# Score vectors from row-layout inputs by broadcast products, broadcast-stationary row matmuls, and a last block whose mask subtraction is split between two engines

A Trainium2 kernel in raw Bass, reviewed for correctness before it was run.

## The reference

~~~python
import numpy as np
import jax
import jax.numpy as jnp
def _softmax(x, axis=-1):
    return jax.nn.softmax(x, axis=axis)
def _gelu(x):
    return jax.nn.gelu(x, approximate=True)
def _silu(x):
    return jax.nn.silu(x)
def _sigmoid(x):
    return jax.nn.sigmoid(x)
def _layernorm(x, axis=-1, eps=1e-05):
    m = jnp.mean(x, axis=axis, keepdims=True)
    v = jnp.var(x, axis=axis, keepdims=True)
    return (x - m) / jnp.sqrt(v + eps)
def _scatter_add(tgt, idx, src, axis=0):
    return tgt.at[idx].add(src)
def _segment_sum(src, seg, n):
    return jax.ops.segment_sum(src, seg, n)
kernel_name = 'mk_adj_resnorm_d1_adj_r2_ec7791'
def setup_inputs(seed: int=0):
    np.random.seed(seed)
    _w = jnp.asarray
    def _rec_inputs():
        import jax
        import jax.numpy as jnp
        _gk = jax.random.key(seed)
        x = -9.806e-05 + 1 * jax.random.normal(jax.random.fold_in(_gk, 1), (4096, 64), jnp.float32)
        _a = jax.random.bernoulli(jax.random.fold_in(_gk, 2), 0.000488281, (4096, 4096))
        adj = _a.astype(jnp.int32)
        return (x, adj)
    x, adj = _rec_inputs()
    def _L0_gnn_setup():
        import jax, jax.numpy as jnp
        import numpy as np
        ALPHA = 0.2
        NEG_BIG = -9000000000000000.0
        key = jax.random.key(seed)
        k1, k2, k3, k4, k5 = jax.random.split(key, 5)
        N, M, F_in, F_out = (4096, 4096, 64, 64)
        item_embs = jax.random.normal(k1, (N, F_in), dtype=jnp.float32)
        entity_embs = jax.random.normal(k2, (M, F_in), dtype=jnp.float32)
        adj = jax.random.randint(k3, (N, M), 0, 2, dtype=jnp.int32)
        W = jax.random.normal(k4, (F_in, F_out), dtype=jnp.float32)
        a = jax.random.normal(k5, (2 * F_out, 1), dtype=jnp.float32)
        return {'item_embs': item_embs, 'entity_embs': entity_embs, 'adj': adj, 'W': W, 'a': a}
    _L0_gnn_all = _L0_gnn_setup()
    _L0_gnn_in = {k: v for k, v in _L0_gnn_all.items() if k in ('entity_embs', 'W', 'a')}
    del _L0_gnn_all
    return {'x': x, 'adj': adj, 'L0_gnn_entity_embs': _L0_gnn_in['entity_embs'], 'L0_gnn_W': _L0_gnn_in['W'], 'L0_gnn_a': _L0_gnn_in['a']}
def reference(x, adj, L0_gnn_entity_embs, L0_gnn_W, L0_gnn_a):
    import jax
    import jax.numpy as jnp
    def _L0_gnn_ref(item_embs, entity_embs, adj, W, a):
        import jax, jax.numpy as jnp
        import numpy as np
        ALPHA = 0.2
        NEG_BIG = -9000000000000000.0
        F_out = W.shape[1]
        Wh = item_embs @ W
        We = entity_embs @ W
        a1 = a[:F_out, 0]
        a2 = a[F_out:, 0]
        scores = (Wh @ a1)[:, None] + (We @ a2)[None, :]
        e = jnp.where(scores > 0, scores, ALPHA * scores)
        e = jnp.where(adj > 0, e, NEG_BIG)
        attention = jax.nn.softmax(e, axis=1)
        entity_emb_weighted = attention @ entity_embs
        h_prime = entity_emb_weighted + item_embs
        return jax.nn.elu(h_prime)
    x = _layernorm(x + _L0_gnn_ref(x, L0_gnn_entity_embs, adj, L0_gnn_W, L0_gnn_a), axis=-1)
    return x
_drawn_inputs = setup_inputs
def setup_inputs(seed=0):
    import zlib
    import numpy as np
    out = dict(_drawn_inputs(seed))
    spreads = {}
    factors = {}
    for name, (base, spread) in spreads.items():
        noise = np.random.default_rng([zlib.crc32(name.encode()), seed]).standard_normal(out[name].shape)
        drawn = base * np.exp(spread * noise) if base else spread * noise
        out[name] = jnp.asarray(drawn.astype(out[name].dtype))
    for name, factor in factors.items():
        out[name] = (out[name] * factor).astype(out[name].dtype)
    return out
~~~

## The kernel before

This version passed the check below.

~~~python
from contextlib import ExitStack
import concourse.bass as bass
from concourse import mybir
ALU = mybir.AluOpType
ACT = mybir.ActivationFunctionType
BF16 = mybir.dt.bfloat16
F32 = mybir.dt.float32
I32 = mybir.dt.int32
U16 = mybir.dt.uint16
AX_X = mybir.AxisListType.X
RMAX = bass.bass_isa.ReduceOp.max
P = 128
ALPHA = 0.2
EPS = 1e-5
WALL = 2.0 ** 90
LEVELS = 65000.0
WIDTHS = (512, 1024, 1024, 1024, 512)
def gat_layernorm(nc: bass.Bass, adj_t, x_t, x_rows, ent_t, ent_rows, w_t, a_cols, out):
    NJ, NI, F = 2 * ent_t.shape[1], 2 * x_t.shape[1], w_t.shape[0]
    WIDTH = WIDTHS
    BLOCKS, IB = len(WIDTH), max(WIDTH)
    START = [sum(WIDTH[:b]) for b in range(BLOCKS)]
    TILES = NJ // P
    PAIRS = TILES // 2
    CH = IB // P
    C_ALL = NI // P
    FE = F + 2
    BANK = 512
    BC = 4
    LAG = 4
    RING = PAIRS + LAG + 3
    AHEAD = 2
    PEEL = LAG + 8
    PR = 4
    with ExitStack() as ctx:
        def sb(name, shape, dt):
            return ctx.enter_context(nc.sbuf_tensor(name, shape, dt))
        def sem(name):
            return ctx.enter_context(nc.semaphore(name))
        aux = ctx.enter_context(nc.psum_tensor("aux", [P, 4 * BANK], F32))
        numer = [ctx.enter_context(nc.psum_tensor(f"numer{i}", [P, IB], F32)) for i in range(2)]
        adj_in = sb("adj_in", [P, 2, 2 * IB], I32)
        walls = sb("walls", [P, RING * 2 * IB], BF16)
        level = sb("level", [P, 2, IB], U16)
        top = sb("top", [P, 2, IB], U16)
        topf = sb("topf", [P, IB], F32)
        diag_a = topf[:, :].rearrange("p (c j) -> p c j", j=P)
        diag_b = sb("diag_b", [P, CH, P], F32)
        row_a = sb("row_a", [P, 2, IB], F32)
        row_b = sb("row_b", [P, 2, IB], F32)
        z = sb("z", [P, 4, IB], F32)
        masked = sb("masked", [P, 2, IB], F32)
        prob = sb("prob", [P, PR, IB], F32)
        ZR = 4
        ent = sb("ent", [P, TILES * FE], F32)
        ent3 = ent[:, :].rearrange("p (t f) -> p t f", f=FE)
        xr = sb("xr", [P, C_ALL, F], F32)
        numer_sb = diag_b[:, :, :].rearrange("p c j -> p (c j)")
        ident = sb("ident", [P, P], F32)
        ones = sb("ones", [P, P], F32)
        wt = sb("wt", [F, F], F32)
        ac = sb("ac", [F, 2], F32)
        wa = sb("wa", [P, 2], F32)
        s2 = sb("s2", [P, TILES], F32)
        s2_08 = sb("s2_08", [P, TILES], F32)
        s2_02 = sb("s2_02", [P, TILES], F32)
        s2_lev = sb("s2_lev", [P, TILES], F32)
        s1 = sb("s1", [P, C_ALL], F32)
        ext = sb("ext", [P, 2], F32)
        gext = sb("gext", [P, 2], F32)
        sc = sb("sc", [P, 4], F32)
        q = sb("q", [P, CH], F32)
        mu = sb("mu", [P, CH], F32)
        sm = sb("sm", [P, CH], F32)
        mx = sb("mx", [P, CH], F32)
        col_a = sb("col_a", [P, CH], F32)
        col_b = sb("col_b", [P, CH], F32)
        bare = sb("bare", [P, C_ALL], F32)
        ent_sum = sb("ent_sum", [P, FE], F32)
        uniform = sb("uniform", [P, CH, FE], F32)
        rden = sb("rden", [P, CH], F32)
        h = sb("h", [P, CH, F], F32)
        neg = sb("neg", [P, CH, F], F32)
        eneg = neg
        y = sb("y", [P, CH, F], F32)
        sq = neg
        mean = sb("mean", [P, CH], F32)
        var = sb("var", [P, CH], F32)
        rstd = sb("rstd", [P, CH], F32)
        wall_col = sb("wall_col", [P, 1], F32)
        half = sb("half", [P, CH], F32)
        yout = neg
        tview = walls[:, (RING - 4) * 2 * IB:RING * 2 * IB].bitcast(F32)
        entT = tview[:, 0:NJ // 2]
        xT = tview[:, NJ // 2:(NJ + NI) // 2]
        adj_loaded = [sem(f"adj_loaded{i}") for i in range(2)]
        w_loaded = sem("w_loaded")
        entT_loaded = sem("entT_loaded")
        xT_loaded = sem("xT_loaded")
        ent_loaded = sem("ent_loaded")
        ent_made = sem("ent_made")
        x_loaded = sem("x_loaded")
        out_stored = sem("out_stored")
        ones_made = sem("ones_made")
        ident_zero = sem("ident_zero")
        ident_made = sem("ident_made")
        pad_made = sem("pad_made")
        wall_made = sem("wall_made")
        half_made = sem("half_made")
        wa_mm = sem("wa_mm")
        wa_made = sem("wa_made")
        s2_mm = sem("s2_mm")
        s1_mm = sem("s1_mm")
        sum_mm = sem("sum_mm")
        setup = sem("setup")
        ext_made = sem("ext_made")
        gext_made = sem("gext_made")
        sum_made = sem("sum_made")
        walls_made = sem("walls_made")
        level_made = sem("level_made")
        top_made = sem("top_made")
        z_made = sem("z_made")
        masked_made = sem("masked_made")
        prob_made = sem("prob_made")
        prob_used = sem("prob_used")
        topf_made = sem("topf_made")
        topT_made = sem("topT_made")
        col = sem("col")
        diag_made = sem("diag_made")
        rows_mm = sem("rows_mm")
        rows_made = sem("rows_made")
        numer_copied = sem("numer_copied")
        numerT_made = sem("numerT_made")
        uniform_made = sem("uniform_made")
        fin = sem("fin")
        eneg_made = sem("eneg_made")
        sq_made = sem("sq_made")
        rstd_made = sem("rstd_made")
        COLS = 7
        FINS = 13
        NEG_AT, Y_AT, VAR_AT = 5, 10, 12
        def slot(b, v, t=0, n=2):
            s = ((PAIRS * b + v) % RING) * (2 * IB)
            return walls[:, bass.ds(s + t * WIDTH[b], n * WIDTH[b])]
        def score_cols(bank):
            return aux[:, bank * BANK:(bank + 2) * BANK].rearrange("p (h t) -> p h t", h=2)[:, :, 0:TILES // 2]
        def score_col(bank, t):
            return score_cols(bank)[:, t // (TILES // 2), t % (TILES // 2):t % (TILES // 2) + 1]
        def steps(eng, do):
            for k in range(BLOCKS + 2):
                for u in range(PEEL):
                    do(k, u)
                if k <= BLOCKS:
                    with eng.Fori(PEEL // 2, PAIRS // 2) as w:
                        do(k, w * 2)
                        do(k, w * 2 + 1, 1)
        def second(k, u, lag=LAG):
            early = isinstance(u, int) and u < lag
            b, v = (k - 2, u + PAIRS - lag) if early else (k - 1, u - lag)
            return (b, v) if 0 <= b < BLOCKS else None
        block = ctx.enter_context(nc.Block())
        @block.sync
        def _(sp):
            sp.dma_start(wt[:, :], w_t).then_inc(w_loaded, 16)
            sp.dma_start(ac[:, :], a_cols).then_inc(w_loaded, 16)
            sp.dma_start(entT[:, :], ent_t).then_inc(entT_loaded, 16)
            def load(k, u, odd):
                if not (k == 0 and isinstance(u, int) and u < 2):
                    sp.wait_ge(walls_made, PAIRS * k + u - 1)
                w = WIDTH[k]
                src = adj_t[NJ * START[k]:NJ * (START[k] + w)].rearrange("(v p m) -> v p m", p=P, m=2 * w)
                src = src[bass.ds(u, 1)].rearrange("v p m -> (v p) m")
                sp.dma_start(adj_in[:, odd, 0:2 * w], src).then_inc(adj_loaded[odd], 16)
            load(0, 0, 0)
            load(0, 1, 1)
            sp.dma_start(xT[:, :], x_t).then_inc(xT_loaded, 16)
            load(0, 2, 0)
            load(0, 3, 1)
            sp.dma_start(xr[:, 0:TILES, :], ent_rows).then_inc(ent_loaded, 16)
            for k in range(BLOCKS + 2):
                if k < BLOCKS:
                    with sp.Fori(2 if k == 0 else 0, 3 * PAIRS // 8) as w:
                        load(k, w * 2, 0)
                        load(k, w * 2 + 1, 1)
                if k == 1:
                    sp.wait_ge(ent_made, 1)
                    sp.dma_start(xr[:, :, :], x_rows).then_inc(x_loaded, 16)
                if k >= 2:
                    b = k - 2
                    sp.wait_ge(fin, FINS * (b + 1))
                    here = slice(START[b] // P, (START[b] + WIDTH[b]) // P)
                    sp.dma_start(out[:, here, :], yout[:, 0:WIDTH[b] // P, :]).then_inc(out_stored, 16)
                if k < BLOCKS:
                    with sp.Fori(3 * PAIRS // 8, PAIRS // 2) as w:
                        load(k, w * 2, 0)
                        load(k, w * 2 + 1, 1)
            sp.wait_ge(out_stored, 16 * BLOCKS)
        @block.scalar
        def _(act):
            def step(k, u, odd=None):
                odd = u % 2 if odd is None and isinstance(u, int) else (odd or 0)
                g = PAIRS * k + u
                if 1 <= k <= BLOCKS and isinstance(u, int) and u == AHEAD + 3:
                    w = WIDTH[k - 1]
                    act.wait_ge(rows_mm, k)
                    nc.scalar.copy(row_a[:, (k - 1) % 2, 0:w], aux[:, 0:w]).then_inc(rows_made, 1)
                    nc.scalar.copy(row_b[:, (k - 1) % 2, 0:w], aux[:, IB:IB + w]).then_inc(rows_made, 1)
                if k >= 2 and isinstance(u, int):
                    b = k - 2
                    w, ch = WIDTH[b], WIDTH[b] // P
                    if u == LAG + AHEAD + 2:
                        act.wait_ge(prob_used, TILES * (b + 1))
                        if b >= 1:
                            act.wait_ge(numerT_made, b)
                        nc.scalar.copy(numer_sb[0:FE, 0:w], numer[b % 2][0:FE, 0:w]).then_inc(numer_copied, 1)
                    if u == LAG + AHEAD + 3:
                        act.wait_ge(fin, FINS * b + NEG_AT)
                        nc.scalar.activation(eneg[:, 0:ch, :], neg[:, 0:ch, :], ACT.Exp).then_inc(eneg_made, 1)
                    if u == LAG + AHEAD + 4:
                        act.wait_ge(fin, FINS * b + Y_AT)
                        nc.scalar.activation(sq[:, 0:ch, :], y[:, 0:ch, :], ACT.Square).then_inc(sq_made, 1)
                if k < BLOCKS:
                    act.wait_ge(adj_loaded[odd], 16 * (PAIRS // 2 * k + 1) + 8 * (u - odd))
                    if k >= 2 or (k == 1 and not (isinstance(u, int) and u < RING - PAIRS)):
                        act.wait_ge(masked_made, 2 * (g - RING + 1))
                    nc.scalar.activation(slot(k, u), adj_in[:, odd, 0:2 * WIDTH[k]], ACT.Relu,
                                         bias=wall_col[:, :], scale=-WALL).then_inc(walls_made, 1)
                if second(k, u, LAG + AHEAD):
                    b, v = second(k, u, LAG + AHEAD)
                    place = 2 * ((odd + LAG + AHEAD) % 2)
                    for t in range(2):
                        n = TILES * b + 2 * v + t
                        act.wait_ge(masked_made, n + 1)
                        if not (b == 0 and isinstance(v, int) and v < PR // 2):
                            act.wait_ge(prob_used, n + 1 - PR)
                        nc.scalar.activation(prob[:, place + t, 0:WIDTH[b]], masked[:, t, 0:WIDTH[b]], ACT.Exp,
                                             bias=s2_02[:, bass.ds(2 * v + t, 1)]).then_inc(prob_made, 1)
                if k == 0 and isinstance(u, int) and u == PEEL - 1:
                    act.wait_ge(s1_mm, 1)
            act.wait_ge(wall_made, 1)
            steps(act, step)
        @block.gpsimd
        def _(pool):
            nc.gpsimd.memset(ident[:, :], 0.0).then_inc(ident_zero, 1)
            pool.wait_ge(ident_zero, 1)
            nc.gpsimd.affine_select(out=ident[:, :], in_=ident[:, :], compare_op=ALU.not_equal, fill=1.0, base=0,
                                    pattern=[[-1, P]], channel_multiplier=1).then_inc(ident_made, 1)
            nc.gpsimd.memset(ent3[:, :, F:FE], 1.0).then_inc(pad_made, 1)
            nc.gpsimd.memset(half[:, :], -0.5).then_inc(half_made, 1)
            pool.wait_ge(ext_made, 2)
            nc.gpsimd.partition_all_reduce(gext[:, :], ext[:, :], P, RMAX).then_inc(gext_made, 1)
            pool.wait_ge(ent_loaded, 16)
            nc.gpsimd.tensor_copy(ent3[:, :, 0:F], xr[:, 0:TILES, :]).then_inc(ent_made, 1)
            def step(k, u, odd=None):
                odd = u % 2 if odd is None and isinstance(u, int) else (odd or 0)
                if k >= 2 and isinstance(u, int) and u == LAG:
                    b = k - 2
                    pool.wait_ge(sum_made, 1)
                    pool.wait_ge(col, COLS * (b + 1))
                    ch, c0 = WIDTH[b] // P, START[b] // P
                    nc.gpsimd.tensor_tensor(uniform[:, 0:ch, :],
                                            bare[:, c0:c0 + ch].unsqueeze(2).to_broadcast([P, ch, FE]),
                                            ent_sum[:, :].unsqueeze(1).to_broadcast([P, ch, FE]),
                                            ALU.mult).then_inc(uniform_made, 1)
                if k >= 2 and isinstance(u, int) and u == LAG + 5:
                    b = k - 2
                    pool.wait_ge(fin, FINS * b + VAR_AT)
                    ch = WIDTH[b] // P
                    nc.gpsimd.tensor_tensor(rstd[:, 0:ch], var[:, 0:ch], half[:, 0:ch], ALU.pow).then_inc(rstd_made, 1)
                if second(k, u):
                    b, v = second(k, u)
                    for t in range(2):
                        n = TILES * b + 2 * v + t
                        pool.wait_ge(z_made, n + 1)
                        if not (b == 0 and isinstance(v, int) and v == 0):
                            pool.wait_ge(prob_made, n - 1)
                        nc.gpsimd.tensor_tensor(masked[:, t, 0:WIDTH[b]], z[:, 2 * ((odd + LAG) % 2) + t, 0:WIDTH[b]],
                                                slot(b, v, t, 1),
                                                ALU.subtract).then_inc(masked_made, 1)
            steps(pool, step)
        @block.vector
        def _(dve):
            n_setup = [0]
            def link(ins):
                n_setup[0] += 1
                ins.then_inc(setup, 1)
                dve.wait_ge(setup, n_setup[0])
            nc.vector.memset(wall_col[:, :], WALL).then_inc(wall_made, 1)
            nc.vector.memset(ones[:, :], 1.0).then_inc(ones_made, 1)
            dve.wait_ge(wa_mm, 1)
            nc.vector.tensor_copy(wa[:, :], aux[:, BANK:BANK + 2]).then_inc(wa_made, 1)
            dve.wait_ge(s2_mm, 1)
            link(nc.vector.tensor_copy(s2[:, :].rearrange("p (h t) -> p h t", h=2), score_cols(0)))
            nc.vector.tensor_reduce(ext[:, 0:1], s2[:, :], AX_X, ALU.max).then_inc(ext_made, 1)
            link(nc.vector.tensor_scalar(s2_lev[:, :], s2[:, :], -1.0, None, ALU.mult))
            nc.vector.tensor_reduce(ext[:, 1:2], s2_lev[:, :], AX_X, ALU.max).then_inc(ext_made, 1)
            nc.vector.tensor_scalar(s2_08[:, :], s2[:, :], 1.0 - ALPHA, None, ALU.mult)
            link(nc.vector.tensor_scalar(s2_02[:, :], s2[:, :], ALPHA, None, ALU.mult))
            dve.wait_ge(gext_made, 1)
            link(nc.vector.tensor_tensor(sc[:, 0:1], gext[:, 0:1], gext[:, 1:2], ALU.add))
            link(nc.vector.tensor_scalar(sc[:, 1:2], sc[:, 0:1], 1e-6, 1.0 / LEVELS, ALU.max, ALU.mult))
            link(nc.vector.reciprocal(sc[:, 2:3], sc[:, 1:2]))
            link(nc.vector.tensor_scalar(s2_lev[:, :], s2[:, :], gext[:, 1:2], sc[:, 2:3], ALU.add, ALU.mult))
            link(nc.vector.tensor_scalar(s2_lev[:, :], s2_lev[:, :], 1.0, None, ALU.add))
            def top_ends(b):
                dve.wait_ge(top_made, (PAIRS - 1) * (b + 1))
                if b >= 1:
                    dve.wait_ge(rows_mm, b)
                w = WIDTH[b]
                nc.vector.tensor_tensor(topf[:, 0:w], top[:, 0, 0:w], top[:, 1, 0:w], ALU.max).then_inc(topf_made, 1)
            def columns(b):
                n = [COLS * b]
                def chain(ins):
                    n[0] += 1
                    ins.then_inc(col, 1)
                    dve.wait_ge(col, n[0])
                ch, c0 = WIDTH[b] // P, START[b] // P
                here = slice(c0, c0 + ch)
                dve.wait_ge(topT_made, b + 1)
                chain(nc.vector.tensor_reduce(q[:, 0:ch], aux[:, 0:WIDTH[b]].rearrange("p (c j) -> p c j", j=P), AX_X, ALU.max))
                chain(nc.vector.tensor_scalar(bare[:, here], q[:, 0:ch], 0.0, None, ALU.is_equal))
                chain(nc.vector.tensor_scalar(mu[:, 0:ch], q[:, 0:ch], sc[:, 1:2], gext[:, 1:2], ALU.mult, ALU.subtract))
                chain(nc.vector.tensor_tensor(sm[:, 0:ch], mu[:, 0:ch], s1[:, here], ALU.add))
                chain(nc.vector.scalar_tensor_tensor(out=mx[:, 0:ch], in0=sm[:, 0:ch], scalar=ALPHA, in1=sm[:, 0:ch],
                                                     op0=ALU.mult, op1=ALU.max))
                chain(nc.vector.tensor_tensor(col_a[:, 0:ch], s1[:, here], mx[:, 0:ch], ALU.subtract))
                chain(nc.vector.scalar_tensor_tensor(out=col_b[:, 0:ch], in0=s1[:, here], scalar=ALPHA, in1=mx[:, 0:ch],
                                                     op0=ALU.mult, op1=ALU.subtract))
                if b == 0:
                    dve.wait_ge(ident_made, 1)
                for d, c in ((diag_a, col_a), (diag_b, col_b)):
                    nc.vector.tensor_tensor(d[:, 0:ch, :], ident[:, :].unsqueeze(1).to_broadcast([P, ch, P]),
                                            c[:, 0:ch].unsqueeze(2).to_broadcast([P, ch, P]),
                                            ALU.mult).then_inc(diag_made, 1)
            def finish(b, part):
                n = [FINS * b + {0: 0, 1: NEG_AT, 2: Y_AT, 3: VAR_AT}[part]]
                def chain(ins, hold=True):
                    n[0] += 1
                    ins.then_inc(fin, 1)
                    if hold:
                        dve.wait_ge(fin, n[0])
                ch, c0 = WIDTH[b] // P, START[b] // P
                wide = [P, ch, F]
                xs = xr[:, c0:c0 + ch, :]
                if part == 0:
                    dve.wait_ge(numerT_made, b + 1)
                    dve.wait_ge(uniform_made, b + 1)
                    banks, per = ch // BC, BC * FE
                    tr = aux[:, 0:banks * BANK].rearrange("p (a r) -> p a r", r=BANK)[:, :, 0:per]
                    uni = uniform[:, 0:ch, :].rearrange("p (a c) f -> p a (c f)", a=banks)
                    chain(nc.vector.tensor_tensor(uni, tr, uni, ALU.add))
                    chain(nc.vector.reciprocal(rden[:, 0:ch].unsqueeze(2), uniform[:, 0:ch, F:F + 1]))
                    chain(nc.vector.tensor_tensor(h[:, 0:ch, :], uniform[:, 0:ch, 0:F], rden[:, 0:ch].unsqueeze(2).to_broadcast(wide),
                                                  ALU.mult))
                    if b == 0:
                        dve.wait_ge(x_loaded, 16)
                    chain(nc.vector.tensor_tensor(h[:, 0:ch, :], h[:, 0:ch, :], xs, ALU.add))
                    if b >= 1:
                        dve.wait_ge(out_stored, 16 * b)
                    chain(nc.vector.tensor_scalar(neg[:, 0:ch, :], h[:, 0:ch, :], 0.0, None, ALU.min), hold=False)
                if part == 1:
                    dve.wait_ge(eneg_made, b + 1)
                    chain(nc.vector.scalar_tensor_tensor(out=h[:, 0:ch, :], in0=h[:, 0:ch, :], scalar=0.0, in1=eneg[:, 0:ch, :],
                                                         op0=ALU.max, op1=ALU.add))
                    chain(nc.vector.scalar_tensor_tensor(out=h[:, 0:ch, :], in0=h[:, 0:ch, :], scalar=-1.0, in1=xs,
                                                         op0=ALU.add, op1=ALU.add))
                    chain(nc.vector.tensor_reduce(mean[:, 0:ch], h[:, 0:ch, :], AX_X, ALU.add))
                    chain(nc.vector.tensor_scalar(mean[:, 0:ch], mean[:, 0:ch], 1.0 / F, None, ALU.mult))
                    chain(nc.vector.tensor_tensor(y[:, 0:ch, :], h[:, 0:ch, :], mean[:, 0:ch].unsqueeze(2).to_broadcast(wide),
                                                  ALU.subtract), hold=False)
                if part == 2:
                    dve.wait_ge(sq_made, b + 1)
                    chain(nc.vector.tensor_reduce(var[:, 0:ch], sq[:, 0:ch, :], AX_X, ALU.add))
                    chain(nc.vector.tensor_scalar(var[:, 0:ch], var[:, 0:ch], 1.0 / F, EPS, ALU.mult, ALU.add), hold=False)
                if part == 3:
                    dve.wait_ge(rstd_made, b + 1)
                    chain(nc.vector.tensor_tensor(yout[:, 0:ch, :], y[:, 0:ch, :],
                                                  rstd[:, 0:ch].unsqueeze(2).to_broadcast(wide), ALU.mult), hold=False)
            def step(k, u, odd=None):
                g = PAIRS * k + u
                fixed = isinstance(u, int)
                odd = u % 2 if odd is None and fixed else (odd or 0)
                if 1 <= k <= BLOCKS and fixed and u == 0:
                    top_ends(k - 1)
                if k < BLOCKS:
                    dve.wait_ge(walls_made, g + 1)
                    first = fixed and u == 0
                    dst = top if first else level
                    if first and k >= 1:
                        dve.wait_ge(topf_made, k)
                    if not first and not (k == 0 and fixed and u == 1):
                        dve.wait_ge(top_made, (PAIRS - 1) * k + u - 1)
                    for t in range(2):
                        nc.vector.tensor_scalar(dst[:, t, 0:WIDTH[k]], slot(k, u, t, 1), 0.0, s2_lev[:, bass.ds(2 * u + t, 1)],
                                                ALU.is_equal, ALU.mult).then_inc(level_made, 1)
                sec = second(k, u)
                for t in range(2):
                    if sec:
                        b, v = sec
                        n = TILES * b + 2 * v + t
                        if fixed and v == 0 and t == 0:
                            dve.wait_ge(rows_made, 2 * (b + 1))
                        if not (b == 0 and fixed and v < ZR // 2):
                            dve.wait_ge(masked_made, n + 1 - ZR)
                        nc.vector.scalar_tensor_tensor(out=z[:, 2 * ((odd + LAG) % 2) + t, 0:WIDTH[b]],
                                                       in0=row_a[:, b % 2, 0:WIDTH[b]],
                                                       scalar=s2_08[:, bass.ds(2 * v + t, 1)], in1=row_b[:, b % 2, 0:WIDTH[b]],
                                                       op0=ALU.add, op1=ALU.max).then_inc(z_made, 1)
                    if t == 0 and k < BLOCKS and not first:
                        dve.wait_ge(level_made, 2 * (g + 1))
                        now = top[:, :, 0:WIDTH[k]]
                        nc.vector.tensor_tensor(now, now, level[:, :, 0:WIDTH[k]],
                                                ALU.max).then_inc(top_made, 1)
                if 1 <= k <= BLOCKS and fixed and u == 1:
                    columns(k - 1)
                if k >= 2 and fixed and LAG + 2 <= u <= LAG + 5:
                    finish(k - 2, u - LAG - 2)
                if k == 0 and fixed and u == PEEL - 1:
                    dve.wait_ge(s1_mm, 1)
                    link(nc.vector.tensor_copy(s1[:, :].rearrange("p (h t) -> p h t", h=2), score_cols(2)))
                    dve.wait_ge(sum_mm, 1)
                    nc.vector.tensor_copy(ent_sum[:, :], numer[1][:, 0:FE]).then_inc(sum_made, 1)
            steps(dve, step)
        @block.tensor
        def _(pe):
            pe.wait_ge(w_loaded, 32)
            nc.tensor.matmul(aux[0:F, BANK:BANK + 2], wt[:, :], ac[:, :], start=True, stop=True)
            nc.tensor.matmul(aux[F:P, BANK:BANK + 2], wt[:, :], ac[:, :], start=True, stop=True).then_inc(wa_mm, 1)
            pe.wait_ge(wa_made, 1)
            pe.wait_ge(entT_loaded, 16)
            for t in (t + h * TILES // 2 for t in range(TILES // 2) for h in range(2)):
                lo, at = F * (t // (TILES // 2)), t % (TILES // 2) * P
                mm = nc.tensor.matmul(score_col(0, t), entT[lo:lo + F, at:at + P], wa[lo:lo + F, 1:2],
                                      start=True, stop=True)
            mm.then_inc(s2_mm, 1)
            pe.wait_ge(xT_loaded, 16)
            for t in (t + h * C_ALL // 2 for t in range(C_ALL // 2) for h in range(2)):
                lo, at = F * (t // (C_ALL // 2)), t % (C_ALL // 2) * P
                mm = nc.tensor.matmul(score_col(2, t), xT[lo:lo + F, at:at + P], wa[lo:lo + F, 0:1],
                                      start=True, stop=True)
            mm.then_inc(s1_mm, 1)
            pe.wait_ge(ent_made, 1)
            pe.wait_ge(pad_made, 1)
            pe.wait_ge(ones_made, 1)
            for t in range(TILES):
                mm = nc.tensor.matmul(numer[1][:, 0:FE], ones[:, :], ent3[:, t, :],
                                      start=(t == 0), stop=(t == TILES - 1))
            mm.then_inc(sum_mm, 1)
            pe.wait_ge(ident_made, 1)
            def step(k, u, odd=None):
                fixed = isinstance(u, int)
                odd = u % 2 if odd is None and fixed else (odd or 0)
                if 1 <= k <= BLOCKS and fixed and u == 0:
                    b = k - 1
                    pe.wait_ge(topf_made, b + 1)
                    if b == 0:
                        pe.wait_ge(sum_made, 1)
                    if b >= 2:
                        pe.wait_ge(fin, FINS * (b - 2) + 1)
                    for c in range(WIDTH[b] // P):
                        mm = nc.tensor.transpose(aux[:, c * P:(c + 1) * P], topf[:, c * P:(c + 1) * P], ident[:, :])
                    mm.then_inc(topT_made, 1)
                if 1 <= k <= BLOCKS and fixed and u == 1:
                    b = k - 1
                    pe.wait_ge(diag_made, 2 * (b + 1))
                    for r, d in enumerate((diag_a, diag_b)):
                        dflat = d[:, :, :].rearrange("p c j -> p (c j)")
                        for i in range(WIDTH[b] // BANK):
                            mm = nc.tensor.matmul(aux[:, r * IB + i * BANK:r * IB + (i + 1) * BANK], ones[:, :],
                                                  dflat[:, i * BANK:(i + 1) * BANK], start=True, stop=True)
                    mm.then_inc(rows_mm, 1)
                if k >= 2 and fixed and u == LAG + 1:
                    b = k - 2
                    pe.wait_ge(numer_copied, b + 1)
                    if k <= BLOCKS:
                        pe.wait_ge(rows_made, 2 * k)
                    if b >= 1:
                        pe.wait_ge(fin, FINS * (b - 1) + 1)
                    for c in range(WIDTH[b] // P):
                        at = c // BC * BANK + c % BC * FE
                        mm = nc.tensor.transpose(aux[:, at:at + FE], numer_sb[0:FE, c * P:(c + 1) * P],
                                                 ident[0:FE, 0:FE])
                    mm.then_inc(numerT_made, 1)
                if second(k, u):
                    b, v = second(k, u)
                    first = fixed and v == 0
                    last = fixed and v == PAIRS - 1
                    for t in range(2):
                        pe.wait_ge(prob_made, TILES * b + 2 * v + t + 1)
                        if first and t == 0 and b >= 2:
                            pe.wait_ge(numer_copied, b - 1)
                        for i in range(WIDTH[b] // BANK):
                            mm = nc.tensor.matmul(numer[b % 2][0:FE, i * BANK:(i + 1) * BANK],
                                                  ent[:, bass.ds((2 * v + t) * FE, FE)],
                                                  prob[:, 2 * ((odd + LAG) % 2) + t, i * BANK:(i + 1) * BANK],
                                                  start=first and t == 0, stop=last and t == 1)
                        mm.then_inc(prob_used, 1)
            for k in range(BLOCKS + 2):
                for u in range(PAIRS if k <= BLOCKS else PEEL):
                    step(k, u)
def kernel(x, adj, L0_gnn_entity_embs, L0_gnn_W, L0_gnn_a):
    import numpy as np
    import concourse.bacc as bacc
    from concourse.bass_utils import run_bass_kernel_spmd
    x, adj, ent, w, a = (np.asarray(v) for v in (x, adj, L0_gnn_entity_embs, L0_gnn_W, L0_gnn_a))
    n_i, n_j = adj.shape
    f = w.shape[1]
    pairs = n_j // 256
    cut = [sum(WIDTHS[:b]) for b in range(len(WIDTHS) + 1)]
    assert cut[-1] == n_i
    arrays = {
        "adj_t": np.concatenate([adj[lo:hi].reshape(hi - lo, pairs, 2, 128).transpose(1, 3, 2, 0).reshape(-1)
                                 for lo, hi in zip(cut, cut[1:])]),
        "x_t": x.reshape(2, n_i // 2, f).transpose(0, 2, 1).reshape(2 * f, n_i // 2),
        "x_rows": x.reshape(n_i // 128, 128, f).transpose(1, 0, 2),
        "ent_t": ent.reshape(2, n_j // 2, f).transpose(0, 2, 1).reshape(2 * f, n_j // 2),
        "ent_rows": ent.reshape(n_j // 128, 128, f).transpose(1, 0, 2),
        "w_t": w.T,
        "a_cols": a.reshape(2, f).T,
    }
    arrays = {k: np.ascontiguousarray(v) for k, v in arrays.items()}
    nc = bacc.Bacc("TRN2", target_bir_lowering=False, num_devices=1)
    args = {k: nc.dram_tensor(k, v.shape, mybir.dt.from_np(v.dtype), kind="ExternalInput").ap()
            for k, v in arrays.items()}
    out = nc.dram_tensor("out", (128, n_i // 128, f), F32, kind="ExternalOutput").ap()
    gat_layernorm(nc, out=out, **args)
    r = run_bass_kernel_spmd(nc, [arrays], core_ids=[0])
    return r.results[0]["out"].transpose(1, 0, 2).reshape(n_i, f)
~~~

## The change

The change drops the transposed copies of `x` and the entities. It broadcasts `W·a` to every partition with two small matmuls and forms `s1` and `s2` as row-wise products and sums. Setup operands are parked in `prob`, `z` and `masked` before those buffers are needed. The diagonal tiles behind `row_a` and `row_b` give way to matmuls with a broadcast column as stationary operand and `ident` as moving operand. In the last block the vector engine takes one of every four mask subtractions from GpSimd, and the copy of `ent_sum` moves from setup into block 1.

~~~diff
--- before.py
+++ after.py
@@ -14,10 +14,11 @@
 EPS = 1e-5
 WALL = 2.0 ** 90
 LEVELS = 65000.0
 WIDTHS = (512, 1024, 1024, 1024, 512)
-def gat_layernorm(nc: bass.Bass, adj_t, x_t, x_rows, ent_t, ent_rows, w_t, a_cols, out):
-    NJ, NI, F = 2 * ent_t.shape[1], 2 * x_t.shape[1], w_t.shape[0]
+def gat_layernorm(nc: bass.Bass, adj_t, x_rows, ent_rows, w_t, a_cols, out):
+    F = w_t.shape[0]
+    NJ, NI = P * ent_rows.shape[1], P * x_rows.shape[1]
     WIDTH = WIDTHS
     BLOCKS, IB = len(WIDTH), max(WIDTH)
     START = [sum(WIDTH[:b]) for b in range(BLOCKS)]
     TILES = NJ // P
@@ -43,10 +44,8 @@
         walls = sb("walls", [P, RING * 2 * IB], BF16)
         level = sb("level", [P, 2, IB], U16)
         top = sb("top", [P, 2, IB], U16)
         topf = sb("topf", [P, IB], F32)
-        diag_a = topf[:, :].rearrange("p (c j) -> p c j", j=P)
-        diag_b = sb("diag_b", [P, CH, P], F32)
         row_a = sb("row_a", [P, 2, IB], F32)
         row_b = sb("row_b", [P, 2, IB], F32)
         z = sb("z", [P, 4, IB], F32)
         masked = sb("masked", [P, 2, IB], F32)
@@ -54,14 +53,14 @@
         ZR = 4
         ent = sb("ent", [P, TILES * FE], F32)
         ent3 = ent[:, :].rearrange("p (t f) -> p t f", f=FE)
         xr = sb("xr", [P, C_ALL, F], F32)
-        numer_sb = diag_b[:, :, :].rearrange("p c j -> p (c j)")
+        numer_sb = sb("numer_sb", [P, IB], F32)
         ident = sb("ident", [P, P], F32)
         ones = sb("ones", [P, P], F32)
         wt = sb("wt", [F, F], F32)
         ac = sb("ac", [F, 2], F32)
-        wa = sb("wa", [P, 2], F32)
+        wa = sb("wa", [P, 2, F], F32)
         s2 = sb("s2", [P, TILES], F32)
         s2_08 = sb("s2_08", [P, TILES], F32)
         s2_02 = sb("s2_02", [P, TILES], F32)
         s2_lev = sb("s2_lev", [P, TILES], F32)
@@ -89,17 +88,18 @@
         rstd = sb("rstd", [P, CH], F32)
         wall_col = sb("wall_col", [P, 1], F32)
         half = sb("half", [P, CH], F32)
         yout = neg
-        tview = walls[:, (RING - 4) * 2 * IB:RING * 2 * IB].bitcast(F32)
-        entT = tview[:, 0:NJ // 2]
-        xT = tview[:, NJ // 2:(NJ + NI) // 2]
+        ent_in = prob[:, 0:2, :].rearrange("p t i -> p (t i)")[:, 0:TILES * F].rearrange("p (t f) -> p t f", f=F)
+        ent_wa = z[:, 0:2, :].rearrange("p t i -> p (t i)")[:, 0:TILES * F].rearrange("p (t f) -> p t f", f=F)
+        x_wa = masked[:, :, :].rearrange("p t i -> p (t i)")[:, 0:C_ALL * F].rearrange("p (t f) -> p t f", f=F)
         adj_loaded = [sem(f"adj_loaded{i}") for i in range(2)]
         w_loaded = sem("w_loaded")
-        entT_loaded = sem("entT_loaded")
-        xT_loaded = sem("xT_loaded")
         ent_loaded = sem("ent_loaded")
         ent_made = sem("ent_made")
+        x_wa_made = sem("x_wa_made")
+        s1_made = sem("s1_made")
+        dve_masked = sem("dve_masked")
         x_loaded = sem("x_loaded")
         out_stored = sem("out_stored")
         ones_made = sem("ones_made")
         ident_zero = sem("ident_zero")
@@ -108,10 +108,8 @@
         wall_made = sem("wall_made")
         half_made = sem("half_made")
         wa_mm = sem("wa_mm")
         wa_made = sem("wa_made")
-        s2_mm = sem("s2_mm")
-        s1_mm = sem("s1_mm")
         sum_mm = sem("sum_mm")
         setup = sem("setup")
         ext_made = sem("ext_made")
         gext_made = sem("gext_made")
@@ -125,9 +123,8 @@
         prob_used = sem("prob_used")
         topf_made = sem("topf_made")
         topT_made = sem("topT_made")
         col = sem("col")
-        diag_made = sem("diag_made")
         rows_mm = sem("rows_mm")
         rows_made = sem("rows_made")
         numer_copied = sem("numer_copied")
         numerT_made = sem("numerT_made")
@@ -141,12 +138,19 @@
         NEG_AT, Y_AT, VAR_AT = 5, 10, 12
         def slot(b, v, t=0, n=2):
             s = ((PAIRS * b + v) % RING) * (2 * IB)
             return walls[:, bass.ds(s + t * WIDTH[b], n * WIDTH[b])]
-        def score_cols(bank):
-            return aux[:, bank * BANK:(bank + 2) * BANK].rearrange("p (h t) -> p h t", h=2)[:, :, 0:TILES // 2]
-        def score_col(bank, t):
-            return score_cols(bank)[:, t // (TILES // 2), t % (TILES // 2):t % (TILES // 2) + 1]
+        def masked_ready(eng, b, v, t, odd):
+            if b < BLOCKS - 1:
+                eng.wait_ge(masked_made, TILES * b + 2 * v + t + 1)
+                return
+            twos = (v - odd) // 2
+            if odd and t:
+                eng.wait_ge(dve_masked, twos + 1)
+            else:
+                eng.wait_ge(masked_made, TILES * b + twos * 3 + 2 * odd + t + 1)
+        def dves_own(b, t, odd):
+            return b == BLOCKS - 1 and odd == 1 and t == 1
         def steps(eng, do):
             for k in range(BLOCKS + 2):
                 for u in range(PEEL):
                     do(k, u)
@@ -162,9 +166,9 @@
         @block.sync
         def _(sp):
             sp.dma_start(wt[:, :], w_t).then_inc(w_loaded, 16)
             sp.dma_start(ac[:, :], a_cols).then_inc(w_loaded, 16)
-            sp.dma_start(entT[:, :], ent_t).then_inc(entT_loaded, 16)
+            sp.dma_start(ent_in, ent_rows).then_inc(ent_loaded, 16)
             def load(k, u, odd):
                 if not (k == 0 and isinstance(u, int) and u < 2):
                     sp.wait_ge(walls_made, PAIRS * k + u - 1)
                 w = WIDTH[k]
@@ -172,20 +176,16 @@
                 src = src[bass.ds(u, 1)].rearrange("v p m -> (v p) m")
                 sp.dma_start(adj_in[:, odd, 0:2 * w], src).then_inc(adj_loaded[odd], 16)
             load(0, 0, 0)
             load(0, 1, 1)
-            sp.dma_start(xT[:, :], x_t).then_inc(xT_loaded, 16)
             load(0, 2, 0)
             load(0, 3, 1)
-            sp.dma_start(xr[:, 0:TILES, :], ent_rows).then_inc(ent_loaded, 16)
+            sp.dma_start(xr[:, :, :], x_rows).then_inc(x_loaded, 16)
             for k in range(BLOCKS + 2):
                 if k < BLOCKS:
                     with sp.Fori(2 if k == 0 else 0, 3 * PAIRS // 8) as w:
                         load(k, w * 2, 0)
                         load(k, w * 2 + 1, 1)
-                if k == 1:
-                    sp.wait_ge(ent_made, 1)
-                    sp.dma_start(xr[:, :, :], x_rows).then_inc(x_loaded, 16)
                 if k >= 2:
                     b = k - 2
                     sp.wait_ge(fin, FINS * (b + 1))
                     here = slice(START[b] // P, (START[b] + WIDTH[b]) // P)
@@ -229,15 +229,15 @@
                     b, v = second(k, u, LAG + AHEAD)
                     place = 2 * ((odd + LAG + AHEAD) % 2)
                     for t in range(2):
                         n = TILES * b + 2 * v + t
-                        act.wait_ge(masked_made, n + 1)
+                        masked_ready(act, b, v, t, (odd + LAG + AHEAD) % 2)
+                        if b == 0 and isinstance(v, int) and v == 0:
+                            act.wait_ge(ent_made, 1)
                         if not (b == 0 and isinstance(v, int) and v < PR // 2):
                             act.wait_ge(prob_used, n + 1 - PR)
                         nc.scalar.activation(prob[:, place + t, 0:WIDTH[b]], masked[:, t, 0:WIDTH[b]], ACT.Exp,
                                              bias=s2_02[:, bass.ds(2 * v + t, 1)]).then_inc(prob_made, 1)
-                if k == 0 and isinstance(u, int) and u == PEEL - 1:
-                    act.wait_ge(s1_mm, 1)
             act.wait_ge(wall_made, 1)
             steps(act, step)
         @block.gpsimd
         def _(pool):
@@ -248,10 +248,12 @@
             nc.gpsimd.memset(ent3[:, :, F:FE], 1.0).then_inc(pad_made, 1)
             nc.gpsimd.memset(half[:, :], -0.5).then_inc(half_made, 1)
             pool.wait_ge(ext_made, 2)
             nc.gpsimd.partition_all_reduce(gext[:, :], ext[:, :], P, RMAX).then_inc(gext_made, 1)
-            pool.wait_ge(ent_loaded, 16)
-            nc.gpsimd.tensor_copy(ent3[:, :, 0:F], xr[:, 0:TILES, :]).then_inc(ent_made, 1)
+            nc.gpsimd.tensor_copy(ent3[:, :, 0:F], ent_in).then_inc(ent_made, 1)
+            pool.wait_ge(x_loaded, 16)
+            nc.gpsimd.tensor_tensor(x_wa, xr[:, :, :], wa[:, 0, :].unsqueeze(1).to_broadcast([P, C_ALL, F]),
+                                    ALU.mult).then_inc(x_wa_made, 1)
             def step(k, u, odd=None):
                 odd = u % 2 if odd is None and isinstance(u, int) else (odd or 0)
                 if k >= 2 and isinstance(u, int) and u == LAG:
                     b = k - 2
@@ -270,9 +272,13 @@
                 if second(k, u):
                     b, v = second(k, u)
                     for t in range(2):
                         n = TILES * b + 2 * v + t
+                        if dves_own(b, t, (odd + LAG) % 2):
+                            continue
                         pool.wait_ge(z_made, n + 1)
+                        if b == 0 and isinstance(v, int) and v == 0:
+                            pool.wait_ge(s1_made, 1)
                         if not (b == 0 and isinstance(v, int) and v == 0):
                             pool.wait_ge(prob_made, n - 1)
                         nc.gpsimd.tensor_tensor(masked[:, t, 0:WIDTH[b]], z[:, 2 * ((odd + LAG) % 2) + t, 0:WIDTH[b]],
                                                 slot(b, v, t, 1),
@@ -287,11 +293,14 @@
                 dve.wait_ge(setup, n_setup[0])
             nc.vector.memset(wall_col[:, :], WALL).then_inc(wall_made, 1)
             nc.vector.memset(ones[:, :], 1.0).then_inc(ones_made, 1)
             dve.wait_ge(wa_mm, 1)
-            nc.vector.tensor_copy(wa[:, :], aux[:, BANK:BANK + 2]).then_inc(wa_made, 1)
-            dve.wait_ge(s2_mm, 1)
-            link(nc.vector.tensor_copy(s2[:, :].rearrange("p (h t) -> p h t", h=2), score_cols(0)))
+            nc.vector.tensor_copy(wa[:, :, :].rearrange("p s f -> p (s f)"), aux[:, 0:2 * F]).then_inc(wa_made, 1)
+            dve.wait_ge(ent_loaded, 16)
+            dve.wait_ge(wa_made, 1)
+            link(nc.vector.tensor_tensor(ent_wa, ent_in, wa[:, 1, :].unsqueeze(1).to_broadcast([P, TILES, F]),
+                                         ALU.mult))
+            link(nc.vector.tensor_reduce(s2[:, :], ent_wa, AX_X, ALU.add))
             nc.vector.tensor_reduce(ext[:, 0:1], s2[:, :], AX_X, ALU.max).then_inc(ext_made, 1)
             link(nc.vector.tensor_scalar(s2_lev[:, :], s2[:, :], -1.0, None, ALU.mult))
             nc.vector.tensor_reduce(ext[:, 1:2], s2_lev[:, :], AX_X, ALU.max).then_inc(ext_made, 1)
             nc.vector.tensor_scalar(s2_08[:, :], s2[:, :], 1.0 - ALPHA, None, ALU.mult)
@@ -316,8 +325,12 @@
                     dve.wait_ge(col, n[0])
                 ch, c0 = WIDTH[b] // P, START[b] // P
                 here = slice(c0, c0 + ch)
                 dve.wait_ge(topT_made, b + 1)
+                if b == 0:
+                    dve.wait_ge(s1_made, 1)
+                else:
+                    dve.wait_ge(rows_mm, b)
                 chain(nc.vector.tensor_reduce(q[:, 0:ch], aux[:, 0:WIDTH[b]].rearrange("p (c j) -> p c j", j=P), AX_X, ALU.max))
                 chain(nc.vector.tensor_scalar(bare[:, here], q[:, 0:ch], 0.0, None, ALU.is_equal))
                 chain(nc.vector.tensor_scalar(mu[:, 0:ch], q[:, 0:ch], sc[:, 1:2], gext[:, 1:2], ALU.mult, ALU.subtract))
                 chain(nc.vector.tensor_tensor(sm[:, 0:ch], mu[:, 0:ch], s1[:, here], ALU.add))
@@ -325,14 +338,8 @@
                                                      op0=ALU.mult, op1=ALU.max))
                 chain(nc.vector.tensor_tensor(col_a[:, 0:ch], s1[:, here], mx[:, 0:ch], ALU.subtract))
                 chain(nc.vector.scalar_tensor_tensor(out=col_b[:, 0:ch], in0=s1[:, here], scalar=ALPHA, in1=mx[:, 0:ch],
                                                      op0=ALU.mult, op1=ALU.subtract))
-                if b == 0:
-                    dve.wait_ge(ident_made, 1)
-                for d, c in ((diag_a, col_a), (diag_b, col_b)):
-                    nc.vector.tensor_tensor(d[:, 0:ch, :], ident[:, :].unsqueeze(1).to_broadcast([P, ch, P]),
-                                            c[:, 0:ch].unsqueeze(2).to_broadcast([P, ch, P]),
-                                            ALU.mult).then_inc(diag_made, 1)
             def finish(b, part):
                 n = [FINS * b + {0: 0, 1: NEG_AT, 2: Y_AT, 3: VAR_AT}[part]]
                 def chain(ins, hold=True):
                     n[0] += 1
@@ -399,14 +406,23 @@
                         b, v = sec
                         n = TILES * b + 2 * v + t
                         if fixed and v == 0 and t == 0:
                             dve.wait_ge(rows_made, 2 * (b + 1))
-                        if not (b == 0 and fixed and v < ZR // 2):
+                        mine = (odd + LAG) % 2
+                        if b == BLOCKS - 1 and not (fixed and v < ZR // 2):
+                            masked_ready(dve, b, v - ZR // 2, t, mine)
+                        elif not (b == 0 and fixed and v < ZR // 2):
                             dve.wait_ge(masked_made, n + 1 - ZR)
                         nc.vector.scalar_tensor_tensor(out=z[:, 2 * ((odd + LAG) % 2) + t, 0:WIDTH[b]],
                                                        in0=row_a[:, b % 2, 0:WIDTH[b]],
                                                        scalar=s2_08[:, bass.ds(2 * v + t, 1)], in1=row_b[:, b % 2, 0:WIDTH[b]],
                                                        op0=ALU.add, op1=ALU.max).then_inc(z_made, 1)
+                        if dves_own(b, t, mine):
+                            w = WIDTH[b]
+                            dve.wait_ge(z_made, n + 1)
+                            dve.wait_ge(prob_made, n - 1)
+                            nc.vector.tensor_tensor(masked[:, t, 0:w], z[:, 2 * mine + t, 0:w], slot(b, v, t, 1),
+                                                    ALU.subtract).then_inc(dve_masked, 1)
                     if t == 0 and k < BLOCKS and not first:
                         dve.wait_ge(level_made, 2 * (g + 1))
                         now = top[:, :, 0:WIDTH[k]]
                         nc.vector.tensor_tensor(now, now, level[:, :, 0:WIDTH[k]],
@@ -415,31 +431,21 @@
                     columns(k - 1)
                 if k >= 2 and fixed and LAG + 2 <= u <= LAG + 5:
                     finish(k - 2, u - LAG - 2)
                 if k == 0 and fixed and u == PEEL - 1:
-                    dve.wait_ge(s1_mm, 1)
-                    link(nc.vector.tensor_copy(s1[:, :].rearrange("p (h t) -> p h t", h=2), score_cols(2)))
+                    dve.wait_ge(x_wa_made, 1)
+                    nc.vector.tensor_reduce(s1[:, :], x_wa, AX_X, ALU.add).then_inc(s1_made, 1)
+                if k == 1 and fixed and u == LAG:
                     dve.wait_ge(sum_mm, 1)
                     nc.vector.tensor_copy(ent_sum[:, :], numer[1][:, 0:FE]).then_inc(sum_made, 1)
             steps(dve, step)
         @block.tensor
         def _(pe):
             pe.wait_ge(w_loaded, 32)
-            nc.tensor.matmul(aux[0:F, BANK:BANK + 2], wt[:, :], ac[:, :], start=True, stop=True)
-            nc.tensor.matmul(aux[F:P, BANK:BANK + 2], wt[:, :], ac[:, :], start=True, stop=True).then_inc(wa_mm, 1)
-            pe.wait_ge(wa_made, 1)
-            pe.wait_ge(entT_loaded, 16)
-            for t in (t + h * TILES // 2 for t in range(TILES // 2) for h in range(2)):
-                lo, at = F * (t // (TILES // 2)), t % (TILES // 2) * P
-                mm = nc.tensor.matmul(score_col(0, t), entT[lo:lo + F, at:at + P], wa[lo:lo + F, 1:2],
+            for n in range(2):
+                mm = nc.tensor.matmul(aux[:, n * F:(n + 1) * F], ac[:, n:n + 1].to_broadcast([F, P]), wt[:, :],
                                       start=True, stop=True)
-            mm.then_inc(s2_mm, 1)
-            pe.wait_ge(xT_loaded, 16)
-            for t in (t + h * C_ALL // 2 for t in range(C_ALL // 2) for h in range(2)):
-                lo, at = F * (t // (C_ALL // 2)), t % (C_ALL // 2) * P
-                mm = nc.tensor.matmul(score_col(2, t), xT[lo:lo + F, at:at + P], wa[lo:lo + F, 0:1],
-                                      start=True, stop=True)
-            mm.then_inc(s1_mm, 1)
+            mm.then_inc(wa_mm, 1)
             pe.wait_ge(ent_made, 1)
             pe.wait_ge(pad_made, 1)
             pe.wait_ge(ones_made, 1)
             for t in range(TILES):
@@ -461,14 +467,14 @@
                         mm = nc.tensor.transpose(aux[:, c * P:(c + 1) * P], topf[:, c * P:(c + 1) * P], ident[:, :])
                     mm.then_inc(topT_made, 1)
                 if 1 <= k <= BLOCKS and fixed and u == 1:
                     b = k - 1
-                    pe.wait_ge(diag_made, 2 * (b + 1))
-                    for r, d in enumerate((diag_a, diag_b)):
-                        dflat = d[:, :, :].rearrange("p c j -> p (c j)")
-                        for i in range(WIDTH[b] // BANK):
-                            mm = nc.tensor.matmul(aux[:, r * IB + i * BANK:r * IB + (i + 1) * BANK], ones[:, :],
-                                                  dflat[:, i * BANK:(i + 1) * BANK], start=True, stop=True)
+                    pe.wait_ge(col, COLS * (b + 1))
+                    for n, c in enumerate((col_a, col_b)):
+                        for i in range(WIDTH[b] // P):
+                            mm = nc.tensor.matmul(aux[:, n * IB + i * P:n * IB + (i + 1) * P],
+                                                  c[:, i:i + 1].to_broadcast([P, P]), ident[:, :],
+                                                  start=True, stop=True)
                     mm.then_inc(rows_mm, 1)
                 if k >= 2 and fixed and u == LAG + 1:
                     b = k - 2
                     pe.wait_ge(numer_copied, b + 1)
@@ -510,11 +516,9 @@
     assert cut[-1] == n_i
     arrays = {
         "adj_t": np.concatenate([adj[lo:hi].reshape(hi - lo, pairs, 2, 128).transpose(1, 3, 2, 0).reshape(-1)
                                  for lo, hi in zip(cut, cut[1:])]),
-        "x_t": x.reshape(2, n_i // 2, f).transpose(0, 2, 1).reshape(2 * f, n_i // 2),
         "x_rows": x.reshape(n_i // 128, 128, f).transpose(1, 0, 2),
-        "ent_t": ent.reshape(2, n_j // 2, f).transpose(0, 2, 1).reshape(2 * f, n_j // 2),
         "ent_rows": ent.reshape(n_j // 128, 128, f).transpose(1, 0, 2),
         "w_t": w.T,
         "a_cols": a.reshape(2, f).T,
     }
~~~

## The check

The check is the build for the chip, then a run in the instruction-level simulator with its race detector on. The run must end, and the outputs must be finite and agree with the reference within bounds. The ways it can end:

A. it passes
B. a data race: two accesses to the same memory (SBUF, PSUM or DRAM) that nothing orders, a PSUM bank conflict among them
C. a semaphore race: a wait that different increments can meet, or an increment or clear that is not ordered with a wait and can change what the wait sees
D. deadlock or hang: instructions wait on each other for ever, whether the build finds the cycle, the simulator stops, or the run times out
E. NaN or inf turns up in an output or on the way
F. wrong values: finite, but they differ from the reference by more than the check allows
G. a read of memory that was never written or still holds another tile's data, or an access out of bounds
H. the build refuses the kernel: no space, an operand or instruction that the hardware rules do not allow, or a check of the builder such as low-precision accumulation
I. the chip stops the program with an error

## The review, before the run

Constants: TILES 32, PAIRS 16, LAG 4, AHEAD 2, RING 23, PEEL 12, BLOCKS 5.

**Least trusted: `sum_made`.** Its only increment is the DVE copy `nc.vector.tensor_copy(ent_sum[:, :], numer[1][:, 0:FE]).then_inc(sum_made, 1)`. That copy used to run at `k == 0`, `u == PEEL - 1`; it now runs under `if k == 1 and fixed and u == LAG`, step (1,4).

The PE waiter did not move. At (1,0), before transposing `topf`, PE still runs `if b == 0: pe.wait_ge(sum_made, 1)`. The three hops are:
- DVE at (1,0) runs `top_ends(0)` and raises `topf_made` to 1.
- PE at (1,0) passes `topf_made`, then needs `sum_made >= 1`. It cannot issue the transposes that raise `topT_made`.
- DVE at (1,1) enters `columns(0)` and stops at `dve.wait_ge(topT_made, b + 1)`, which needs 1. Its queue is in order, so (1,4) is never reached.

PE waits for DVE (1,4), and DVE waits for PE (1,0). No other instruction raises either semaphore. ACT then stops at (1,5) on `rows_mm`, Pool at (1,4) on `z_made`, and SP on `walls_made`. The cycle does not depend on timing.

**Does anything fail before it?**
- `wa`: `out[p,f] = sum_o a[o]·W[f,o]`, which is right on every partition. Both matmuls write bank 0 with `start=True` in disjoint columns, each a complete group. DVE reads after `wa_mm`; PE then moves to `numer[1]`. Safe.
- `s2`, `s1`: `[p, t]` is row `128t+p`, matching the old score columns. The new product and sum are linked. Safe.
- `ent_in` in `prob[0:2]`: DVE waits `ent_loaded`. Pool's copy follows `ext_made >= 2`, which follows DVE's read. ACT's first overwrite waits `ent_made`. Safe.
- `ent_wa` in `z[0:2]`: written and read by DVE with links, reused at (1,4). Safe.
- `x_wa` in `masked`: Pool waits `x_loaded`, DVE reduces after `x_wa_made`, and Pool's first overwrite waits `s1_made`. Safe.
- `walls`: no score input is parked there now, so dropping ACT's `s1_mm` wait is sound.
- `xr`: loaded once, with nothing overwritten.
- SBUF: a sum over the tensors gives about 212,440 bytes per partition against about 208 KiB. `wa` grows by 504 bytes and `numer_sb` replaces `diag_b` byte for byte. This is tight, but it fits with modest padding.
- Step-0 stationary operands (`ac[:, n:n+1].to_broadcast([F, P])`) are new here. Nothing shown forbids them, so a small build risk remains.

**Later code, if it were reached.**
- Row matmuls: with `c[:, i:i+1]` broadcast as stationary and `ident` moving, `out[p,j] = c[j]`. That is correct, and `col >= 7(b+1)` covers both columns.
- Last block: GpSimd makes 3 increments per two pairs. `TILES * b + twos * 3 + 2 * odd + t + 1` gives 1, 2 and 3 within a group, and the fourth tile uses `dve_masked >= twos + 1`. The counts match.
- ACT's wall-reuse wait peaks at 2·(79−22) = 114, below the 128 increments of blocks 0 to 3.
- DVE's own subtraction waits `z_made >= n+1` and `prob_made >= n-1`, so tile n−2 has left `masked[:, 1]`. ACT makes that probability at step v+5, which needs only earlier DVE work. No second cycle found.

**Repair.** PE's early `sum_made` wait must move to before `numer[1]` is first overwritten (block 1, step (2,4)), or the copy must return to before `columns(0)`.

A 1%, B 3%, C 1%, D 87%, E 0.5%, F 1%, G 0.5%, H 5.5%, I 0.5%.

Forecast: D.

## The result

The version deadlocked.

~~~text
DeadlockException: Deadlock detected!
simulate(): machine quiescent with 44 timeline(s) still parked — deadlock:
  core 0 I-1464: parked on SemWait { wait: SyncWait { sync_type: semaphore, id: 126, ant_name: Some("z_made"), wait_mode: sem_ge_imm, wait_value: Some(1), wait_reg: None }, receive_overhead_ns: 8 }
  core 0 I-2380: parked on SemWait { wait: SyncWait { sync_type: semaphore, id: 131, ant_name: Some("topT_made"), wait_mode: sem_ge_imm, wait_value: Some(1), wait_reg: None }, receive_overhead_ns: 11 }
  core 0 I-3795: parked on DeviceAcquire { device: Engine { engine: PE, component: WAIT_STAGE }, role: OTHER, parts: DeviceParts { mask: 65535, mode: 0 } }
  core 0 I-3795: parked on SemWait { wait: SyncWait { sync_type: semaphore, id: 122, ant_name: Some("sum_made"), wait_mode: sem_ge_imm, wait_value: Some(1), wait_reg: None }, receive_overhead_ns: 29 }
  core 0 I-3796: parked on DeviceAcquire { device: Engine { engine: PE, component: WAIT_STAGE }, role: OTHER, parts: DeviceParts { mask: 65535, mode: 0 } }
  core 0 I-3797: parked on DeviceAcquire { device: Engine { engine: PE, component: WAIT_STAGE }, role: OTHER, parts: DeviceParts { mask: 65535, mode: 0 } }
  core 0 I-3798: parked on DeviceAcquire { device: Engine { engine: PE, component: WAIT_STAGE }, role: OTHER, parts: DeviceParts { mask: 65535, mode: 0 } }
  core 0 I-3800: parked on DeviceAcquire { device: Engine { engine: PE, component: WAIT_STAGE }, role: OTHER, parts: DeviceParts { mask: 65535, mode: 0 } }
  core 0 I-3801: parked on DeviceAcquire { device: Engine { engine: PE, component: WAIT_STAGE }, role: OTHER, parts: DeviceParts { mask: 65535, mode: 0 } }
  core 0 I-3802: parked on DeviceAcquire { device: Engine { engine: PE, component: WAIT_STAGE }, role: OTHER, parts: DeviceParts { mask: 65535, mode: 0 } }
  core 0 I-3803: parked on DeviceAcquire { device: Engine { engine: PE, component: WAIT_STAGE }, role: OTHER, parts: DeviceParts { mask: 65535, mode: 0 } }
  core 0 I-3806: parked on DeviceAcquire { device: Engine { engine: PE, component: ISSUE_QUEUE }, role: OTHER, parts: DeviceParts { mask: 65535, mode: 0 } }
  core 0 I-4391: parked on SemWait { wait: SyncWait { sync_type: semaphore, id: 123, ant_name: Some("walls_made"), wait_mode: sem_ge_reg, wait_value: None, wait_reg: Some("SP_tmp_129") }, receive_overhead_ns: 0 }
  core 0 I-440: parked on SemWait { wait: SyncWait { sync_type: semaphore, id: 133, ant_name: Some("rows_mm"), wait_mode: sem_ge_imm, wait_value: Some(1), wait_reg: None }, receive_overhead_ns: 8 }
~~~

## The repair

A later version passed the same check. Against the failing version:

~~~diff
--- before.py
+++ after.py
@@ -460,7 +460,7 @@
                     b = k - 1
                     pe.wait_ge(topf_made, b + 1)
                     if b == 0:
-                        pe.wait_ge(sum_made, 1)
+                        pe.wait_ge(wa_made, 1)
                     if b >= 2:
                         pe.wait_ge(fin, FINS * (b - 2) + 1)
                     for c in range(WIDTH[b] // P):
@@ -495,6 +495,8 @@
                         pe.wait_ge(prob_made, TILES * b + 2 * v + t + 1)
                         if first and t == 0 and b >= 2:
                             pe.wait_ge(numer_copied, b - 1)
+                        if first and t == 0 and b == 1:
+                            pe.wait_ge(sum_made, 1)
                         for i in range(WIDTH[b] // BANK):
                             mm = nc.tensor.matmul(numer[b % 2][0:FE, i * BANK:(i + 1) * BANK],
                                                   ent[:, bass.ds((2 * v + t) * FE, FE)],
~~~

## Which parts matter

Each of these was run through the same check:

- only the part of the repair at lines 463 to 463 (from `pe.wait_ge(sum_made, 1)`) of the failing version: passed the check
- only the part of the repair at lines 498 to 498 (from `for i in range(WIDTH[b] // BANK):`) of the failing version: deadlocked, as before

## Why

**Fault.** The change moved the only increment of `sum_made` later in the vector engine's program and left an early waiter on the tensor engine where it was.

The increment is `nc.vector.tensor_copy(ent_sum[:, :], numer[1][:, 0:FE]).then_inc(sum_made, 1)`. It used to sit under `if k == 0 and fixed and u == PEEL - 1:` and now sits under `if k == 1 and fixed and u == LAG:`, which is step (1,4). At step (1,0) the tensor engine still runs `if b == 0:` / `pe.wait_ge(sum_made, 1)` before it issues the transposes of `topf`.

**Code order.**
- Tensor engine, step (1,0): wait `topf_made`, wait `sum_made`, transposes, `mm.then_inc(topT_made, 1)`.
- Vector engine: step (1,0) raises `topf_made` in `top_ends(0)`. Step (1,1) calls `columns(0)`, which begins with `dve.wait_ge(topT_made, b + 1)`. Step (1,4) raises `sum_made`.

The tensor engine passes `topf_made` and stops at `sum_made >= 1`. The vector engine stops at `topT_made >= 1`, three steps before the copy. Each holds behind its own wait the increment the other needs, and no other line raises either semaphore.

**The message.** The wait values fix the trips.
- `topT_made` with value 1 is `b + 1` for b = 0, so the vector engine is in `columns(0)` at (1,1). `sum_made` with value 1, on I-3795, which the message also lists at the PE wait stage, is the tensor engine's wait at (1,0).
- `rows_mm` with value 1 is ScalarE at k = 1, `u == AHEAD + 3`, step (1,5).
- `z_made` with value 1 is GpSimd at tile 0, step (1,4).
- `walls_made` on the sync engine follows from ScalarE. By then ScalarE has issued 16 + 5 = 21 wall writes, and `load(1, 7)` needs 16 + 7 - 1 = 22. The printed wait takes its value from a register, so that number is counted from the code.

The last three are victims of the cycle. The other PE entries queue behind the parked wait.

**Repair.** Replacing the wait at line 463 with `pe.wait_ge(wa_made, 1)` breaks the cycle. `wa_made` is raised in setup, when the vector engine has copied `aux[:, 0:2 * F]`, which lies in the bank the transposes overwrite. That part alone passed. The other part alone deadlocked as before, because the early wait was still there.

This is a cure. The transposes write `aux`, while the `ent_sum` copy reads `numer[1]`, so the transposes cannot disturb that copy. `numer[1]` is first overwritten by block 1, at step (2,4).

The added `if first and t == 0 and b == 1:` / `pe.wait_ge(sum_made, 1)` states that ordering directly, but the code already provides it:
- At (2,4) GpSimd runs `pool.wait_ge(sum_made, 1)` before it makes tile 32 of `masked`.
- ScalarE's exponential of that tile waits for it.
- The tensor engine's first block-1 matmul waits for `prob_made` 33.

This agrees with the run of the first part alone.

**Not settled.** `wa_made` also looks implied, since the vector engine waits for it long before it raises `topf_made`; deleting the line outright was not run. Moving the copy back before `columns(0)` was not run either.

## On a chip

The same hang should occur on a chip, since two in-order instruction streams each wait on an increment that stands behind the other's wait, and no timing can change that. This rests on the code and on the Trainium skill's page "Debugging Trainium Hangs", which lists an unsatisfiable set of semaphore waits as a cause of kernel hangs. No chip run is shown.

## The review in hindsight

The review was right on cause and letter. The deciding step was to find the single increment of `sum_made`, read its new position as step (1,4), and set it beside the waiter that had stayed: "The PE waiter did not move." From there it placed `columns(0)` at (1,1), between the two, and the cycle closed. Its list of secondary waits (`rows_mm`, `z_made`, `walls_made`) matches the tool's.

One flaw lies in its repair. It wrote that, unless the copy went back, the wait "must move to before `numer[1]` is first overwritten (block 1, step (2,4))". The run of the first part alone passed with no such wait. GpSimd's `pool.wait_ge(sum_made, 1)` at (2,4), ahead of the `masked` tile that leads to `prob_made` 33, already orders the copy before that overwrite. With the copy left at (1,4), the wait had to leave step (1,0); a new one at (2,4) was optional.

Its doubt about the broadcast stationary operands and the tight SBUF sum did not come true, since the program was built and simulated.

## What to carry to other kernels

When an instruction that increments a semaphore is moved later in its engine's program, list every wait on that semaphore. For each, check that the producer does not meet, before its new place, a wait that depends on the waiter's later code, directly or through other engines.

When a change alters which buffer a wait protects, ask again whether the wait belongs where it stands. Here what `sum_made` had left to guard on the tensor engine was the overwrite of `numer[1]`, while the wait still stood before writes to `aux`.
